# A change to a kernel

A Trainium2 kernel in raw Bass. Each change is traced through the code before it is run; then its result is given, and at the end why.

## The inputs

From the reference program:

~~~python
kernel_name = 'mk_macaron_d1_jaxref_r8_326379'
_drawn_inputs = setup_inputs
def setup_inputs(seed: int=0):
    np.random.seed(seed)
    _w = jnp.asarray
    def _L0_attn_setup():
        import jax, jax.numpy as jnp
        import numpy as np
        H = 16
        G = 4
        MAX_POS = 128
        key = jax.random.key(seed)
        ks = jax.random.split(key, 6)
        B, T, D = (8, 128, 128)
        hd = D // H
        s = 0.02
        return {'x': jax.random.normal(ks[0], (B, T, D), jnp.float32), 'Wq': jax.random.normal(ks[1], (D, D), jnp.float32) * s, 'Wk': jax.random.normal(ks[2], (hd * G, D), jnp.float32) * s, 'Wv': jax.random.normal(ks[3], (hd * G, D), jnp.float32) * s, 'Wo': jax.random.normal(ks[4], (D, D), jnp.float32) * s, 'E': jax.random.normal(ks[5], (2 * MAX_POS - 1, hd), jnp.float32) * s}
    _L0_attn_in = _L0_attn_setup()
    def _L0_ffn_setup():
        import jax, jax.numpy as jnp
        import numpy as np
        D_MODEL = 128
        M = 64
        INNER = 16
        key = jax.random.key(seed)
        ks = jax.random.split(key, 9)
        def init(k, shape, fan_in):
            bound = 1.0 / np.sqrt(fan_in)
            return jax.random.uniform(k, shape, jnp.float32, -bound, bound)
        x = jax.random.normal(ks[0], (16, 512, D_MODEL), dtype=jnp.float32)
        Win = init(ks[1], (D_MODEL, M), D_MODEL)
        bin_ = init(ks[2], (M,), D_MODEL)
        W1 = init(ks[3], (M, INNER), 1)
        b1 = init(ks[4], (M, INNER), 1)
        W2 = init(ks[5], (M, INNER), INNER)
        b2 = init(ks[6], (M,), INNER)
        Wout = init(ks[7], (M, D_MODEL), M)
        bout = init(ks[8], (D_MODEL,), M)
        return {'x': x, 'Win': Win, 'bin_': bin_, 'W1': W1, 'b1': b1, 'W2': W2, 'b2': b2, 'Wout': Wout, 'bout': bout}
    _L0_ffn_in = _L0_ffn_setup()
    _d = {'L0_attn_x': _L0_attn_in['x'], 'L0_attn_Wq': _L0_attn_in['Wq'], 'L0_attn_Wk': _L0_attn_in['Wk'], 'L0_attn_Wv': _L0_attn_in['Wv'], 'L0_attn_Wo': _L0_attn_in['Wo'], 'L0_attn_E': _L0_attn_in['E'], 'L0_ffn_Win': _L0_ffn_in['Win'], 'L0_ffn_bin_': _L0_ffn_in['bin_'], 'L0_ffn_W1': _L0_ffn_in['W1'], 'L0_ffn_b1': _L0_ffn_in['b1'], 'L0_ffn_W2': _L0_ffn_in['W2'], 'L0_ffn_b2': _L0_ffn_in['b2'], 'L0_ffn_Wout': _L0_ffn_in['Wout'], 'L0_ffn_bout': _L0_ffn_in['bout']}
    _x0 = _d['L0_attn_x']
    _d['L0_attn_x'] = jax.random.normal(jax.random.fold_in(jax.random.key(seed), 1), (2, 1024, 128), dtype=_x0.dtype)
    del _x0
    return _d
def setup_inputs(seed=0):
    import zlib
    import numpy as np
    out = dict(_drawn_inputs(seed))
    spreads = {}
    factors = {'L0_attn_Wq': 8.0,
     'L0_attn_Wk': 8.0,
     'L0_attn_Wv': 8.0,
     'L0_attn_Wo': 8.0,
     'L0_attn_E': 8.0,
     'L0_ffn_bin_': 8.0}
    for name, (base, spread) in spreads.items():
        noise = np.random.default_rng([zlib.crc32(name.encode()), seed]).standard_normal(out[name].shape)
        drawn = base * np.exp(spread * noise) if base else spread * noise
        out[name] = jnp.asarray(drawn.astype(out[name].dtype))
    for name, factor in factors.items():
        out[name] = (out[name] * factor).astype(out[name].dtype)
    return out
~~~

## The kernel

This version passes the check below. Parts that the changes do not touch are left out, as marked.

~~~python
from contextlib import ExitStack
import concourse.bass as bass
from concourse import mybir
F32 = mybir.dt.float32
BF16 = mybir.dt.bfloat16
ALU = mybir.AluOpType
ACT = mybir.ActivationFunctionType
AX_X = mybir.AxisListType.X
P = 128
B, T, D = 2, 1024, 128
H, G, HD = 16, 4, 8
REACH = 127
NE = 2 * REACH + 1
M, INNER = 64, 16
EPS = 1e-5
NT = B * T // P
QT = T // P
UNITS = B * H // 2
BANK = 512
NEAR = 3 * P
QEW = 256
SLOT = P + 4 * P * QEW + P
SETS = 3
QSETS = 5
KSETS = 2
QE_SLOTS = 4
HB = 64
Q_PART = (0, 0, 0, 1, 1, 2)
K_PART = (0, 1, 2, 0, 1, 0)
KS = HD * len(Q_PART)
KM = KS + 3
# ... lines 32 to 40 left out
             (10, 6, 11, 7, 12, 13, 8, 14, 9, 15),
             (13, 9, 14, 10, 11, 15, 12))
for made, summed, shared in zip(ACT_ORDER, DVE_ORDER, PE_UNITS):
    assert sorted(made) == list(range(shared + ACT_UNITS)) and sorted(summed) == list(range(shared, INNER))
# ... lines 45 to 51 stand in the diff
AT_SLOT = SLOTS - Q_LEAD
NORM_SLOT = SLOTS - S_LEAD - 1
XNT_SLOT = NORM_SLOT + 3
S_SLOT = XNT_SLOT + 1
# ... lines 56 to 63 left out
def rings():
# ... lines 65 to 80 left out
    for n in range(-S_LEAD, SLOTS + 2):
# ... lines 82 to 86 left out
        for t in range(4):
            if 0 <= n < SLOTS:
                t_entry(("exp", n, t), banks)
# ... lines 90 to 97 left out
                if n in (AT_SLOT + 2, AT_SLOT + 3):
                    s_next(("proj", n - AT_SLOT - 2))
            if 0 <= n + S_LEAD < SLOTS:
                s_next(("score", n + S_LEAD, t))
# ... lines 102 to 107 stand in the diff
    first = sum(RELUS[:n - RELU_SLOT])
    return ACT_ORDER[2][first:first + RELUS[n - RELU_SLOT]]
def wait(eng, sem, value):
    if value > 0:
        eng.wait_ge(sem, value)
# ... lines 113 to 118 left out
def runs_of(tiles, qt):
    out = []
    for i, kt in enumerate(tiles):
# ... lines 122 to 132 left out
    quarter = j // 2
    return quarter, quarter % 2, 4 * (quarter // 2) + 2 * (j % 2)
def macaron_attention(nc, x, w_rows, w_channels, E_t, e_masks, k_shift, b_out, out):
    with ExitStack() as ctx:
        def sb(name, shape, dt):
            return ctx.enter_context(nc.sbuf_tensor(name, shape, dt))
        def sem(name):
            return ctx.enter_context(nc.semaphore(name))
        q_rows = nc.dram_tensor("q_rows", [KS, UNITS, 2 * T], BF16, kind="Internal").ap()
        k_rows = nc.dram_tensor("k_rows", [KM, B, 2, G, T], BF16, kind="Internal").ap()
        qe_dram = nc.dram_tensor("qe_dram", [QE_SLOTS * 4, SLOT], F32, kind="Internal").ap()
        ps = ctx.enter_context(nc.psum_tensor("ps", [P, 8, BANK], F32))
        ident = sb("ident", [P, P], F32)
        x1 = sb("x1", [P, NT, D], F32)
        attn = sb("attn", [P, QT, B * D], F32)
# ... lines 148 to 154 left out
        w_chan = sb("w_chan", [P, 3 * INNER + 2 + D], F32)
# ... lines 156 to 158 left out
        kshift = sb("kshift", [2 * G * HD, 1], F32)
        bout = sb("bout", [P, D], F32)
        minus_half = sb("minus_half", [P, NT], F32)
        zeros = sb("zeros", [4 * QE_SLOTS, P], F32)
        e_mask = sb("e_mask", [P, 3], F32)
        e_rows = sb("e_rows", [P, QEW], BF16)
        bias = sb("bias", [P, SETS, 2, QT, BANK], F32)
        q_set = sb("q_set", [P, QSETS, 2, T], BF16)
        k_set = sb("k_set", [P, KSETS, 2, T], BF16)
        qe_stage = sb("qe_stage", [P, 2, QT, QEW], F32)
        q_last = sb("q_last", [P, 2, 4, 4], F32)
        probs = sb("probs", [P, 8, BANK], F32)
        score_copy = sb("score_copy", [P, 2, BANK], BF16)
# ... lines 172 to 179 stand in the diff
        w2_diag = sb("w2_diag", [P, max(PE_UNITS), P], F32)
        late_rows = sb("late_rows", [P, 3 * BANK], F32)
        room = [bias[:, i].rearrange("p h t w -> p (h t w)") for i in range(SETS)]
        used = [0] * SETS
        def part(i, cols, dt=F32):
            words = cols if dt == F32 else cols // 2
            v = room[i][:, used[i]:used[i] + words]
            used[i] += words
            assert used[i] <= 2 * QT * BANK
# ... lines 189 to 198 stand in the diff
        s_t, g_sum, g_t = [[part(1, BANK), late_rows[:, BANK * i:BANK * i + BANK]] for i in range(3)]
        norms = sb("norms", [P, 10 * NT], F32)
# ... lines 201 to 216 stand in the diff
        channels_loaded = sem("channels_loaded")
        e_loaded = sem("e_loaded")
        bout_loaded = sem("bout_loaded")
# ... lines 220 to 225 stand in the diff
        e_step = sem("e_step")
        e_ready = sem("e_ready")
        pads_written = sem("pads_written")
# ... lines 229 to 246 left out
        x_new = sem("x_new")
# ... lines 248 to 255 left out
        q_rest_by_pool = sem("q_rest_by_pool")
        k_cut_by_act = sem("k_cut_by_act")
        k_rest_by_pool = sem("k_rest_by_pool")
        v_cleared = sem("v_cleared")
        v_ready = sem("v_ready")
        q_stored = sem("q_stored")
        k_stored = sem("k_stored")
        q_loaded = [sem(f"q_loaded{s}") for s in range(QSETS)]
        k_loaded = [sem(f"k_loaded{s}") for s in range(KSETS)]
        qe_stored = [sem(f"qe_stored{q}") for q in range(4)]
        bias_loaded = [sem(f"bias_loaded{q}") for q in range(4)]
        q_last_ready = sem("q_last_ready")
        bias_fixing = sem("bias_fixing")
        bias_ready = sem("bias_ready")
        rest_cleared = sem("rest_cleared")
        t_filled = sem("t_filled")
# ... lines 272 to 278 stand in the diff
        o_copied = sem("o_copied")
        recip_ready = sem("recip_ready")
        attn_ready = sem("attn_ready")
        at_in_psum = sem("at_in_psum")
        at_by_act = sem("at_by_act")
        at_by_dve = sem("at_by_dve")
        proj_in_psum = sem("proj_in_psum")
        x2_ready = sem("x2_ready")
# ... lines 287 to 293 stand in the diff
        NORM_BANKS = ((0, 1), (4, 5), (0, 1), (1, 2), (5, 6), (0, 1))
        Q_BANKS, K_BANKS, V_BANK = ((2, 3), (4, 1)), ((0, 1), (2, 4)), (2, 1)
        FFN_S, FFN_HIDDEN = (2, 6, 7, 2), (3, 7, 5, 3)
# ... lines 297 to 302 left out
        def wait_bank(eng, entry):
            before = entry[2]
            if before is not None:
                eng.wait_ge(t_freed if before[0] == "t" else s_freed, before[1] + 1)
        @block.sync
        def _(sp):
            for c in range(2):
                sp.dma_start(x_in[c], x_dram[:, 8 * c:8 * c + 8, :]).then_inc(x_loaded[c], 16)
            sp.wait_ge(consts_ready, 3)
            sp.dma_start(qe_dram[:, 0:P], zeros[:]).then_inc(pads_written, 16)
            sp.dma_start(qe_dram[:, SLOT - P:SLOT], zeros[:]).then_inc(pads_written, 16)
            sp.dma_start(k_rows[KS:KM].rearrange("r b v g t -> (r b v g) t"), ones).then_inc(pads_written, 16)
            def store_q(b, i):
                for r in range(len(Q_PART)):
                    if Q_PART[r] == i:
                        dst = q_rows[HD * r:HD * r + HD, QT * b:QT * b + QT, :].rearrange("d u (h t) -> d (u h) t", h=2)
                        sp.dma_start(dst, q_split[b][:, i, :]).then_inc(q_stored, 16)
            def store_k(b, i):
                for r in range(len(K_PART)):
                    if K_PART[r] == i:
                        dst = k_rows[HD * r:HD * r + HD, b].rearrange("d v g t -> d (v g) t")
                        sp.dma_start(dst, k_split[b][:, i, :]).then_inc(k_stored, 16)
            def load_q(u):
                if u >= QSETS:
                    sp.wait_ge(t_filled, T_DONE[u - QSETS])
                s = u % QSETS
# ... lines 329 to 340 stand in the diff
                sp.wait_ge(t_freed, qe_done(QT * u + 2 * quarter + 1))
                wait(sp, bias_loaded[quarter], 16 * (u - QE_SLOTS + 1))
# ... lines 343 to 362 stand in the diff
            sp.wait_ge(q_stored, PARTS_STORED)
            load_q(0)
            load_q(1)
            for quarter in range(2):
                store_qe(0, quarter)
            for i in range(3):
                sp.wait_ge(k_split_step, (1, 3, 4)[i])
                store_k(0, i)
            for quarter in range(2, 4):
                store_qe(0, quarter)
# ... lines 373 to 419 stand in the diff
            sp.wait_ge(out_stored, 64)
        @block.gpsimd
        def _(pool):
            pool.memset(ident[:], 0.0).then_inc(ident_zero, 1)
# ... lines 424 to 432 stand in the diff
            pool.memset(v_all[:, :, :, :, HD:HD + 1], 1.0).then_inc(v_cleared, 1)
            def rstd_of(r):
                for c in range(2):
                    cols = slice(QT * (r % B) + 4 * c, QT * (r % B) + 4 * c + 4)
# ... lines 437 to 439 left out
            def x_biased_of(b, src):
                bout_all = bout[:].rearrange("p (o d) -> p o d", o=1).broadcast_to([P, QT, D])
                pool.tensor_tensor(x_biased[b], src, bout_all, ALU.add).then_inc(x_biased_ready, 1)
            pool.wait_ge(bout_loaded, 16)
            pool.tensor_scalar(bout[:], bout[:], 0.5, None, ALU.mult).then_inc(bout_halved, 1)
            pool.wait_ge(bout_halved, 1)
            pool.wait_ge(rows_loaded, 16)
            for dst, a, b in ((wq, at_q, at_k), (wk, at_k, at_v)):
                pool.tensor_copy(dst.rearrange("p (d h) -> p d h", d=HD), w_row[:, a:b].rearrange("p (h d) -> p d h", d=HD)
# ... lines 449 to 455 left out
            pool.wait_ge(ident_ready, 1)
            for j in range(max(PE_UNITS)):
                pool.tensor_scalar(w2_diag[:, j, :], ident[:], w2_c[:, j:j + 1], None, ALU.mult).then_inc(diag_ready, 1)
            rstd_of(2)
            def keep_last(u, quarter):
                h, half = quarter % 2, quarter // 2
                pool.wait_ge(t_freed, qe_done(QT * u + 2 * quarter + 1))
                wait(pool, bias_fixing, 3 * (4 * (u - 2) + quarter + 1))
                pool.tensor_copy(q_last[:, u % 2, quarter, :],
                                 qe_stage[:, h, 4 * half:4 * half + 4, NE - 1:NE].rearrange("p t o -> p (t o)")
                                 ).then_inc(q_last_ready, 1)
            def fix(u, quarter):
                h, half = quarter % 2, quarter // 2
                rows = bias[:, u % SETS, h, 4 * half:4 * half + 4, :]
                left, right = rows[:, :, 0:P], rows[:, :, 2 * P:NEAR]
                kept = q_last[:, u % 2, quarter, :].rearrange("p (t o) -> p t o", o=1)
                left, edge = (left[:, 1:4], left[:, 0]) if half == 0 else (left, right[:, 3])
                right, kept = (right, kept) if half == 0 else (right[:, 0:3], kept[:, 0:3])
                number = 4 * u + quarter
                pool.wait_ge(bias_loaded[quarter], 16 * u + 16)
                pool.affine_select(out=left, in_=left, compare_op=ALU.is_ge, fill=0.0, base=-1,
                                   pattern=[[0, left.shape[1]], [1, P]], channel_multiplier=-1).then_inc(bias_fixing, 1)
                pool.memset(edge, 0.0).then_inc(bias_fixing, 1)
                pool.wait_ge(q_last_ready, number + 1)
                pool.tensor_tensor(right, right, kept.broadcast_to([P, right.shape[1], P]), ALU.subtract
                                   ).then_inc(bias_fixing, 1)
# ... lines 482 to 490 stand in the diff
                                                           (k_split, k32, k_rest, k_cut_by_act, k_rest_by_pool)):
                    pool.wait_ge(cut, 1)
                    pool.tensor_tensor(rest[1], value[1], parts[1][:, 0, :], ALU.subtract).then_inc(rest_made, 1)
            def last_parts():
                for parts, rest, cut, rest_made in ((q_split, q_rest, q_cut_by_act, q_rest_by_pool),
                                                    (k_split, k_rest, k_cut_by_act, k_rest_by_pool)):
                    pool.wait_ge(cut, 2)
                    pool.tensor_tensor(parts[1][:, 2, :], rest[1], parts[1][:, 1, :], ALU.subtract).then_inc(rest_made, 1)
            for quarter in range(4):
                keep_last(0, quarter)
            rstd_of(3)
            for quarter in range(4):
# ... lines 503 to 536 stand in the diff
            rstd_of(5)
            pool.wait_ge(t_filled, T_DONE[UNITS - 2])
            x_biased_of(1, x1[:, QT:2 * QT, :])
        @block.scalar
        def _(act):
            def xn_t_copy(r):
                b = r % B
                act.wait_ge(xnt_in_psum, 2 * r + 1)
                act.copy(xn_t[b][:, 0:BANK], ps[:, NORM_BANKS[r][0], :]).then_inc(xnt_by_act, 1)
                if r == 0:
                    act.wait_ge(xnt_in_psum, 2)
                    act.copy(xn_t[b][:, BANK:T], ps[:, NORM_BANKS[r][1], :]).then_inc(xnt_by_act, 1)
            def s_copy(r):
                act.wait_ge(s_in_psum, r + 1)
                act.activation(s_t[r % B], ps[:, FFN_S[r], :], ACT.Identity, bias=bin_c).then_inc(s_by_act, 1)
            def relus(r, order):
                if order:
                    act.wait_ge(s_by_act, r + 1)
                    if r == 2:
                        for quarter in range(4):
                            act.wait_ge(qe_stored[quarter], 16 * UNITS)
                        act.wait_ge(q_last_ready, 4 * UNITS)
# ... lines 559 to 577 left out
            def shift_k(b):
                for c in range(2):
                    act.wait_ge(k_in_psum, 2 * b + c + 1)
                    act.activation(k32[b][:, c * BANK:(c + 1) * BANK], ps[0:2 * G * HD, K_BANKS[b][c], :], ACT.Identity,
                                   bias=kshift[:, 0:1]).then_inc(k_shifted, 1)
            def cut(i):
                for parts, value, rest, done, rest_made in ((q_split, q32, q_rest, q_cut_by_act, q_rest_by_pool),
# ... lines 585 to 587 left out
                    else:
                        act.wait_ge(*((q_scaled, 4) if parts is q_split else (k_shifted, 4)))
# ... lines 590 to 593 left out
            act.dma_start(e_rev[:, 0:NE], E_t).then_inc(e_loaded, 16)
            act.dma_start(e_mask[:], e_masks).then_inc(e_loaded, 16)
            act.dma_start(kshift[:], k_shift.rearrange("(h d) o -> d h o", d=HD), allow_slow_non_contiguous=True).then_inc(e_loaded, 16)
# ... lines 597 to 608 left out
            def stage_qe(j):
                number, from_bank, _ = T_AT["qe", j]
                u = j // QT
                quarter, h, qt = qe_tile(j % QT)
                act.wait_ge(t_filled, number + 1)
                wait(act, qe_stored[quarter], 16 * u)
                wait(act, q_last_ready, 4 * (u - 1) + quarter + 1)
                act.copy(qe_stage[:, h, qt:qt + 2, :].rearrange("p t w -> p (t w)"), ps[:, from_bank, :]).then_inc(t_freed, 1)
            def exponents(n, t):
                number, from_bank, _ = T_AT["exp", n, t]
                act.wait_ge(t_filled, number + 1)
                if t == 0:
                    wait(act, pv_done, n - 1)
                act.activation(probs[:, 4 * (n % 2) + t, :], ps[:, from_bank, :], ACT.Exp).then_inc(t_freed, 1)
            def copy_out(u):
                act.wait_ge(pv_done, QT * u + QT)
                if u:
                    act.wait_ge(s_filled, S_AT["out", u - 1][0] + 1)
                act.copy(o_raw[:], ps[:, OUT_BANK, :]).then_inc(o_copied, 1)
            def attention_rows(c):
                number, from_bank, _ = T_AT["at", c]
                act.wait_ge(t_filled, number + 1)
                dst = at_t[:, c * BANK:(c + 1) * BANK].rearrange("p (t e q) -> p e t q", t=4, e=2)
                act.copy(dst, ps[:, from_bank, :].rearrange("p (e t q) -> p e t q", e=2, t=4)).then_inc(t_freed, 1)
# ... lines 633 to 663 left out
            act.copy(dst, ps[:, 0, :].rearrange("p (e t q) -> p e t q", e=2, t=4)).then_inc(at_by_act, 1)
# ... lines 665 to 668 left out
        def _(dve):
            def layer_norm(r, src):
                f, b = r // B, r % B
                def statistics(c):
                    if f == 0 and c == 0:
                        dve.wait_ge(x_loaded[b], 16)
                    if f > 0:
                        if r == 4:
                            dve.wait_ge(s_freed, S_AT["proj", c][0] + 1)
                        else:
                            dve.wait_ge(*((x_new, 2 * b + c + 1) if f == 1 else (x2_ready, c + 1)))
                    for t in range(4 * c, 4 * c + 4):
                        dve.bn_stats(stats[:, QT * b + t, :], src[:, t, :]).then_inc(stats_ready, 1)
# ... lines 682 to 692 left out
                for t in range(QT):
                    if t % 4 == 0:
                        dve.wait_ge(rstd_ready, 2 * r + t // 4 + 1)
                    dve.tensor_scalar(xn[b][:, t, :], src[:, t, :], mean_var[:, QT * b + t, 0:1],
                                      rstd[:, QT * b + t:QT * b + t + 1], ALU.subtract, ALU.mult).then_inc(xn_ready, 1)
            def xn_t_copy(r):
                b = r % B
                dve.wait_ge(xnt_in_psum, 2 * r + 2)
                dve.tensor_copy(xn_t[b][:, BANK:T], ps[:, NORM_BANKS[r][1], :]).then_inc(xnt_by_dve, 1)
            def hidden_sum(r):
                b = r % B
                dve.wait_ge(s_by_act, r + 1)
                for i, j in enumerate(DVE_ORDER[r]):
# ... lines 706 to 720 left out
                    if i == 0:
                        if r >= B:
                            dve.wait_ge(g_ready, r - 1)
                        dve.tensor_scalar(g_sum[b], unit, w2_c[:, j:j + 1], None, ALU.mult).then_inc(g_step, 1)
                    else:
                        dve.wait_ge(g_step, n)
                        dve.scalar_tensor_tensor(out=g_sum[b], in0=unit, scalar=w2_c[:, j:j + 1],
                                                 in1=g_sum[b], op0=ALU.mult, op1=ALU.add).then_inc(g_step, 1)
# ... lines 729 to 734 left out
            def residual(r, dst):
                b = r % B
                dve.wait_ge(x_biased_ready, r + 1)
                for c in range(2):
                    dve.wait_ge(y_in_psum, 2 * r + c + 1)
                    dve.scalar_tensor_tensor(out=flat(dst[:, 4 * c:4 * c + 4, :]), in0=ps[:, FFN_OUT[r][c], :], scalar=0.5,
                                             in1=flat(x_biased[b][:, 4 * c:4 * c + 4, :]),
                                             op0=ALU.mult, op1=ALU.add).then_inc(x_new, 1)
            def split(parts, value, rest, step):
                dve.tensor_copy(parts[0][:, 0, :], value[0]).then_inc(step, 1)
                dve.wait_ge(step, 1)
                dve.tensor_tensor(rest[0], value[0], parts[0][:, 0, :], ALU.subtract).then_inc(step, 1)
# ... lines 747 to 749 left out
                dve.tensor_tensor(parts[0][:, 2, :], rest[0], parts[0][:, 1, :], ALU.subtract).then_inc(step, 1)
# ... lines 751 to 770 left out
            dve.tensor_copy(e_rev[:, NE:QEW], e_rev[:, NE - 1:NE]).then_inc(e_step, 1)
            dve.wait_ge(e_step, 1)
            dve.tensor_scalar(e_rel, e_rev, e_rev[:, 0:1], None, ALU.subtract).then_inc(e_step, 1)
# ... lines 774 to 776 left out
            dve.tensor_tensor(e_rest, e_rel, e_part[:, 0, :], ALU.subtract).then_inc(e_step, 1)
# ... lines 778 to 780 left out
            dve.tensor_tensor(e_part[:, 2, :], e_rest, e_part[:, 1, :], ALU.subtract).then_inc(e_step, 1)
            dve.wait_ge(e_step, 6)
            dve.tensor_scalar(e_rows[:], e_part[:, 0, :], e_mask[:, 0:1], None, ALU.mult).then_inc(e_ready, 1)
            for i in (1, 2):
                dve.wait_ge(e_ready, i)
                dve.scalar_tensor_tensor(out=e_rows[:], in0=e_part[:, i, :], scalar=e_mask[:, i:i + 1], in1=e_rows[:],
                                         op0=ALU.mult, op1=ALU.add).then_inc(e_ready, 1)
# ... lines 788 to 795 left out
            def score_max(sc, t):
                number, from_bank, _ = S_AT["score", sc, t]
                u, s, par = sc // QT, sc // QT % SETS, sc // QT % 2
                h, qt, _ = score_tile(sc, t)
                tile = QT * h + qt
                dve.wait_ge(s_filled, number + 1)
                if t < 2:
                    if qt % 4 == 0:
                        dve.wait_ge(bias_ready, 4 * u + 2 * (qt // 4) + h + 1)
                    if sc:
                        dve.wait_ge(s_freed, S_AT["score", sc - 1, t][0] + 1)
                    dve.tensor_tensor_reduce(score_copy[:, t, :], ps[:, from_bank, :], bias[:, s, h, qt, :], 1.0, -3.0e38,
                                             ALU.add, ALU.max, near_max[:, par, tile:tile + 1]).then_inc(s_freed, 1)
                else:
                    dve.tensor_reduce(far_max[:, par, tile:tile + 1], ps[:, from_bank, :], AX_X, ALU.max).then_inc(s_freed, 1)
# ... lines 811 to 830 stand in the diff
                o = ps[:, from_bank, :].rearrange("p (h c t j) -> p h c t j", h=2, c=2, t=4)
                dve.reciprocal(o_recip[:].rearrange("p a (t o) -> p a t o", o=1),
                               ps[:, from_bank, :].rearrange("p (a t j) -> p a t j", a=4, t=4)[:, :, :, HD:HD + 1]
                               ).then_inc(recip_ready, 1)
# ... lines 835 to 840 stand in the diff
                    dve.tensor_tensor(dst, o[:, h, :, :, 0:HD], r[:, h].broadcast_to([P, 2, 4, HD]),
                                      ALU.mult).then_inc((attn_ready, s_freed)[h], 1)
            def add_attention(b, c, from_bank, done):
                cols = flat(x1_of[b][:, 4 * c:4 * c + 4, :])
                dve.tensor_tensor(cols, ps[:, from_bank, :], cols, ALU.add).then_inc(done, 1)
            def slot(n):
                for t in range(4):
                    if t == 3:
# ... lines 849 to 852 left out
                        if n in (AT_SLOT + 2, AT_SLOT + 3):
                            number, from_bank, _ = S_AT["proj", n - AT_SLOT - 2]
                            dve.wait_ge(s_filled, number + 1)
                            add_attention(0, n - AT_SLOT - 2, from_bank, s_freed)
# ... lines 857 to 862 left out
                if n == NORM_SLOT:
                    dve.wait_ge(t_filled, T_DONE[UNITS - 3])
# ... lines 865 to 875 left out
            dve.tensor_copy(dst, ps[:, 1, :].rearrange("p (e t q) -> p e t q", e=2, t=4)).then_inc(at_by_dve, 1)
# ... lines 877 to 886 left out
        def _(pe):
# ... lines 888 to 912 left out
            def widen(r):
                b = r % B
                pe.wait_ge(g_ready, r + 1)
                for t in range(QT):
                    rows = slice(M * (t // 4), M * (t // 4) + M)
# ... lines 918 to 939 left out
            pe.wait_ge(ident_ready, 1)
# ... lines 941 to 954 left out
            def qe(j):
                entry = T_AT["qe", j]
                u, s, g = j // QT, j // QT % QSETS, j % 2
                quarter, h, qt = qe_tile(j % QT)
                rows = slice(HB * g, HB * g + KS)
                if j % QT == 0:
                    pe.wait_ge(q_loaded[s], 16 * Q_LOADS * (u // QSETS + 1))
                wait_bank(pe, entry)
# ... lines 963 to 965 left out
                last.then_inc(t_filled, 1)
            def scores(sc, t, g):
                entry = S_AT["score", sc, t]
                u = sc // QT
                s, ks = u % QSETS, u // 2 % KSETS
                h, qt, tiles = score_tile(sc, t)
                rows = slice(HB * g, HB * g + KS)
                runs = runs_of(tiles, qt)
                if sc % (2 * QT) == 0 and t == 0:
                    pe.wait_ge(k_loaded[ks], 16 * K_LOADS * (u // 2 // KSETS + 1))
                wait_bank(pe, entry)
# ... lines 977 to 979 left out
            def exponents(n, t):
                entry = T_AT["exp", n, t]
                u, kt = n // QT, n % QT
                s, qs, ks = u % SETS, u % QSETS, u // 2 % KSETS
                g, half = t % 2, t // 2
                wait_bank(pe, entry)
                out_all = ps[:, entry[1], :].rearrange("p (h q) -> p h q", h=2)
                rows = slice(HB * g, HB * g + 64)
# ... lines 988 to 997 left out
                rows = slice(HB * g, HB * g + KM)
                queries = q_set[rows, qs, :, :].rearrange("p h (t e q) -> p h t e q", e=2, q=64)
                cut = min(max(kt - 4 * half, 0), 4)
                for variant, a, b in ((1, 0, cut), (0, cut, 4)):
                    if a < b:
                        yield pe.matmul(out_all[:, :, 64 * a:64 * b].rearrange("p h (t q) -> p h t q", q=64),
                                        k_set[rows, ks, variant, P * kt:P * kt + P],
                                        queries[:, :, 4 * half + a:4 * half + b, g, :], start=first, stop=True,
                                        skip_group_check=True)
                        first = False
            def weigh(n):
                u, kt = n // QT, n % QT
                if kt == 0:
                    wait(pe, o_copied, u)
                pe.wait_ge(t_freed, T_AT["exp", n, 3][0] + 1)
                for t in range(4):
                    last = pe.matmul(ps[32 * t:32 * t + 32, OUT_BANK, :], v_all[:, u // QT, u // 2 % G, kt, :],
                                     probs[:, 4 * (n % 2) + t, :], start=(kt == 0), stop=(kt == QT - 1))
                last.then_inc(pv_done, 1)
# ... lines 1017 to 1024 stand in the diff
                pe.wait_ge(o_copied, u + 1)
                for c in range(4):
                    last = pe.transpose(ps[:, entry[1], P * c:P * c + P], o_raw[:, P * c:P * c + P], ident[:])
                last.then_inc(s_filled, 1)
            def attention_t(b, c, to_bank, done):
                for chunk in range(4):
                    last = pe.transpose(ps[:, to_bank, P * chunk:P * chunk + P],
                                        attn[:, 4 * c + chunk, b * D:b * D + D], ident[:])
                last.then_inc(done, 1)
            def project_out(c, to_bank, done):
                for t in range(4 * c, 4 * c + 4):
                    last = pe.matmul(ps[:, to_bank, P * (t % 4):P * (t % 4) + P],
                                     at_t[:, P * t:P * t + P], wo, start=True, stop=True)
                last.then_inc(done, 1)
            def together(n, t):
# ... lines 1040 to 1052 left out
                if last_turned is not None:
                    last_turned.then_inc(t_filled, 1)
                if last_scored is not None:
                    last_scored.then_inc(s_filled, 1)
            def slot(n):
                if Q_FIRST <= n + Q_LEAD < SLOTS:
                    qe(n + Q_LEAD)
                if n == AT_SLOT:
                    pe.wait_ge(attn_ready, QT)
                    pe.wait_ge(s_freed, S_AT["out", QT - 1][0] + 1)
                if n in (AT_SLOT, AT_SLOT + 1):
                    entry = T_AT["at", n - AT_SLOT]
# ... lines 1065 to 1071 stand in the diff
                        if 1 <= n <= SLOTS:
                            weigh(n - 1)
                        if (n + M_LEAD) % QT == 0 and 0 <= n + M_LEAD < SLOTS:
                            max_to_rows((n + M_LEAD) // QT)
                        if n % QT == 1 and n > QT:
                            outputs_to_rows(n // QT - 1)
                        if n in (AT_SLOT + 2, AT_SLOT + 3):
                            c = n - AT_SLOT - 2
                            pe.wait_ge(t_freed, T_AT["at", c][0] + 1)
                            entry = S_AT["proj", c]
                            wait_bank(pe, entry)
                            project_out(c, entry[1], s_filled)
# ... lines 1084 to 1094 left out
                if n == XNT_SLOT:
                    pe.wait_ge(s_freed, S_AT["max", UNITS - 1][0] + 1)
# ... lines 1097 to 1114 left out
            pe.wait_ge(attn_ready, UNITS)
            pe.wait_ge(s_freed, S_AT["out", UNITS - 1][0] + 1)
# ... lines 1117 to 1138 left out
    for base in (0, HB):
# ... lines 1140 to 1160 left out
~~~

## The check

Each version is built for the chip and then run in the instruction-level simulator with its race detector on. The run must end, and the outputs must be finite and agree with the reference within bounds. A version can fail by a data race, a semaphore race, a deadlock, NaN or inf, wrong values, a read of memory that it has not written, or a refusal by the build. The simulator fills memory that was never written with NaN and refuses most reads of bytes that still belong to an earlier tile.

## Change 1, to the kernel above

~~~diff
--- before.py
+++ after.py
@@ -45,7 +45,7 @@
 ACT_FIRST = 11
 PE_FIRST = sum(j < PE_UNITS[1] for j in ACT_ORDER[1][:ACT_FIRST])
 S_LEAD = 11
-Q_LEAD = 26
+Q_LEAD = 27
 M_LEAD = 3
 Q_FIRST = 16
 SLOTS = UNITS * QT
@@ -102,6 +102,8 @@
     return t_at, s_at
 T_AT, S_AT = rings()
 T_DONE = [T_AT["exp", QT * u + QT - 1, 3][0] + 1 for u in range(UNITS)]
+T_LOW_BIAS = [T_AT["exp", QT * u + 4, 3][0] + 1 for u in range(UNITS)]
+T_LOW_KEYS = [T_AT["exp", QT * u + 3, 3][0] + 1 for u in range(UNITS)]
 def relus_of(n):
     if not RELU_SLOT <= n < SUM_SLOT:
         return ()
@@ -172,8 +174,10 @@
         near_max = sb("near_max", [P, 2, 2 * QT], F32)
         far_max = sb("far_max", [P, 2, 2 * QT], F32)
         row_max = sb("row_max", [P, 2 * QT], F32)
-        neg_max = sb("neg_max", [2 * QT, P], F32)
-        neg_part = sb("neg_part", [2 * QT, 3, P], BF16)
+        max_rest = sb("max_rest", [P, 2 * QT], F32)
+        max_part = sb("max_part", [P, 3, 2 * QT], BF16)
+        max_row = sb("max_row", [3 * 2 * QT, P], BF16)
+        ident16 = sb("ident16", [P, P], BF16)
         o_raw = sb("o_raw", [P, BANK], F32)
         o_recip = sb("o_recip", [P, 4, 4], F32)
         at_t = sb("at_t", [P, T], F32)
@@ -189,10 +193,13 @@
             return v if dt == F32 else v.bitcast(dt)
         def tiles(i, cols=QT * D):
             return part(i, cols).rearrange("p (t d) -> p t d", d=D)
+        def flat_of(v):
+            return v.rearrange("p t d -> p (t d)")
         def parts3(i):
             return part(i, 3 * T, BF16).rearrange("p (s t) -> p s t", s=3)
-        xn, xn_t, x_biased = [tiles(1), tiles(2)], [part(1, T), part(2, T)], [tiles(1), tiles(2)]
         x_in = [tiles(0), tiles(2)]
+        xn, xn_t, x_biased = [tiles(1), None], [part(1, T), None], [tiles(1), tiles(2)]
+        xn[1], xn_t[1] = tiles(2), part(2, T)
         hidden = qe_stage[:, 0].rearrange("p t w -> p (t w)").rearrange("p (j t) -> p j t", j=4)
         hidden_dve = part(1, ACT_UNITS * BANK).rearrange("p (j t) -> p j t", j=ACT_UNITS)
         hidden_own, h_pre = part(1, BANK), part(1, BANK)
@@ -201,16 +208,17 @@
         stats = norms[:, 0:6 * NT].rearrange("p (t s) -> p t s", t=NT)
         mean_var = norms[:, 6 * NT:8 * NT].rearrange("p (t s) -> p t s", t=NT)
         var_eps, rstd = norms[:, 8 * NT:9 * NT], norms[:, 9 * NT:]
-        e_rev = part(2, QEW)
+        e_rev, e_room = part(2, QEW), part(2, 7 * QEW)
         ones = part(0, 2 * BANK, BF16)[0:3 * QT * B, :]
-        q_split = [parts3(0), parts3(2)]
-        k_split = [v[0:2 * G * HD] for v in (parts3(0), parts3(2))]
-        e_room = q_split[1].rearrange("p s t -> p (s t)").bitcast(F32)
+        q_split = [parts3(0), late_rows[:].bitcast(BF16).rearrange("p (s t) -> p s t", s=3)]
+        k_split = [parts3(0)[0:2 * G * HD],
+                   attn[:].rearrange("p t d -> p (t d)")[:, 0:3 * BANK].bitcast(BF16)
+                   .rearrange("p (s t) -> p s t", s=3)[0:2 * G * HD]]
         e_rel, e_rest = e_room[:, 0:QEW], e_room[:, QEW:2 * QEW]
         e_part = e_room[:, 2 * QEW:4 * QEW].bitcast(BF16)[:, 0:3 * QEW].rearrange("p (s w) -> p s w", s=3)
-        q32 = [v.rearrange("p t d -> p (t d)") for v in xn]
-        q_rest = [v.rearrange("p t d -> p (t d)") for v in x_in]
-        k32 = [v.rearrange("p t d -> p (t d)")[0:2 * G * HD, :] for v in x_biased]
+        q32 = [flat_of(v) for v in xn]
+        q_rest = [flat_of(x_in[0]), part(2, T)]
+        k32 = [v[0:2 * G * HD, :] for v in (flat_of(x_biased[0]), part(2, T))]
         k_rest = [v[0:2 * G * HD, :] for v in xn_t]
         x_loaded = [sem(f"x_loaded{c}") for c in range(2)]
         rows_loaded = sem("rows_loaded")
@@ -220,6 +228,7 @@
         w_sorted_ready = sem("w_sorted_ready")
         ident_zero = sem("ident_zero")
         ident_ready = sem("ident_ready")
+        ident16_ready = sem("ident16_ready")
         consts_ready = sem("consts_ready")
         diag_ready = sem("diag_ready")
         bout_halved = sem("bout_halved")
@@ -272,7 +281,6 @@
         t_freed = sem("t_freed")
         s_filled = sem("s_filled")
         s_freed = sem("s_freed")
-        row_max_ready = sem("row_max_ready")
         max_step = sem("max_step")
         max_rows_placed = sem("max_rows_placed")
         pv_done = sem("pv_done")
@@ -287,7 +295,7 @@
         out_stored = sem("out_stored")
         x_dram = x.rearrange("(t p) d -> p t d", p=P)
         out_dram = out.rearrange("(t p) d -> p t d", p=P)
-        Q_LOADS, K_LOADS = 2, 2
+        Q_LOADS, K_LOADS = 2, 4
         PARTS_STORED = 16 * len(Q_PART)
         def qe_done(j):
             return T_AT["qe", j][0] + 1
@@ -329,12 +337,14 @@
                 for base in (0, HB):
                     sp.dma_start(q_set[base:base + KS, s, :, :].rearrange("p h t -> p (h t)"), q_rows[:, u, :]
                                  ).then_inc(q_loaded[s], 16)
-            def load_k(group):
+            def load_k(group, half):
                 if group >= KSETS:
-                    sp.wait_ge(t_filled, T_DONE[2 * (group - KSETS) + 1])
+                    before = 2 * (group - KSETS) + 1
+                    sp.wait_ge(t_filled, (T_LOW_KEYS, T_DONE)[half][before])
                 s = group % KSETS
+                keys = slice(BANK * half, BANK * half + BANK)
                 for base in (0, HB):
-                    sp.dma_start(k_set[base:base + KM, s, :, :], k_rows[:, group // G, :, group % G, :]
+                    sp.dma_start(k_set[base:base + KM, s, :, keys], k_rows[:, group // G, :, group % G, keys]
                                  ).then_inc(k_loaded[s], 16)
             def store_qe(u, quarter):
                 h, half = quarter % 2, quarter // 2
@@ -343,20 +353,20 @@
                 z = 4 * (u % QE_SLOTS) + quarter
                 dst = qe_dram[z, P:P + 4 * P * QEW].rearrange("(t p w) -> p t w", p=P, w=QEW)
                 sp.dma_start(dst, qe_stage[:, h, 4 * half:4 * half + 4, :]).then_inc(qe_stored[quarter], 16)
-            def load_skewed(u, quarter):
-                h, half = quarter % 2, quarter // 2
-                sp.wait_ge(qe_stored[quarter], 16 * u + 16)
+            def load_skewed(u, half):
                 if u >= SETS:
-                    sp.wait_ge(t_filled, T_DONE[u - SETS])
-                z = 4 * (u % QE_SLOTS) + quarter
-                src = bass.AP(qe_dram.tensor, z * SLOT + P - 1, [[QEW - 1, P], [P * QEW, 4], [1, NEAR]])
-                sp.dma_start(bias[:, u % SETS, h, 4 * half:4 * half + 4, 0:NEAR], src).then_inc(bias_loaded[quarter], 16)
+                    sp.wait_ge(t_filled, (T_LOW_BIAS, T_DONE)[half][u - SETS])
+                for h in range(2):
+                    quarter = 2 * half + h
+                    sp.wait_ge(qe_stored[quarter], 16 * u + 16)
+                    z = 4 * (u % QE_SLOTS) + quarter
+                    src = bass.AP(qe_dram.tensor, z * SLOT + P - 1, [[QEW - 1, P], [P * QEW, 4], [1, NEAR]])
+                    sp.dma_start(bias[:, u % SETS, h, 4 * half:4 * half + 4, 0:NEAR], src).then_inc(bias_loaded[quarter], 16)
             def max_rows(u):
-                sp.wait_ge(max_step, 3 * u + 3)
+                sp.wait_ge(s_freed, S_AT["max", u][0] + 1)
                 for base in (0, HB):
-                    for i in range(3):
-                        row = base + KS + i
-                        sp.dma_start(q_set[row:row + 1, u % QSETS, :, :], neg_part[:, i, :]).then_inc(max_rows_placed, 16)
+                    row = base + KS
+                    sp.dma_start(q_set[row:row + 3, u % QSETS, :, :], max_row[:]).then_inc(max_rows_placed, 16)
             for i in range(3):
                 sp.wait_ge(q_split_step, (1, 3, 4)[i])
                 store_q(0, i)
@@ -373,47 +383,51 @@
             sp.wait_ge(pads_written, 48)
             sp.wait_ge(k_stored, PARTS_STORED)
             load_skewed(0, 0)
+            load_k(0, 0)
+            load_k(0, 1)
             load_skewed(0, 1)
-            load_k(0)
-            load_skewed(0, 2)
-            load_skewed(0, 3)
             for quarter in range(4):
                 store_qe(1, quarter)
             load_q(2)
             sp.wait_ge(g_ready, 2)
             sp.wait_ge(v_in_psum, 1)
-            for quarter in range(4):
-                load_skewed(1, quarter)
+            load_skewed(1, 0)
+            load_skewed(1, 1)
             load_q(3)
-            load_k(1)
+            load_k(1, 0)
+            load_k(1, 1)
             for quarter in range(4):
                 store_qe(2, quarter)
+            sp.wait_ge(x_new, 4)
+            load_skewed(2, 0)
             max_rows(0)
             for i in range(3):
                 sp.wait_ge(*((q_cut_by_act, i + 1) if i < 2 else (q_rest_by_pool, 2)))
                 store_q(1, i)
                 sp.wait_ge(*((k_cut_by_act, i + 1) if i < 2 else (k_rest_by_pool, 2)))
                 store_k(1, i)
-            sp.wait_ge(q_stored, 2 * PARTS_STORED)
-            sp.wait_ge(k_stored, 2 * PARTS_STORED)
             sp.wait_ge(v_in_psum, 2)
-            for quarter in range(4):
-                load_skewed(2, quarter)
+            load_skewed(2, 1)
+            store_qe(3, 0)
             for v in range(UNITS):
                 if v % 2 == 0 and 4 <= v + 2 < UNITS:
-                    load_k((v + 2) // 2)
-                for quarter in range(4):
-                    if quarter == 2 and v + 4 < UNITS:
-                        load_q(v + 4)
-                    if 1 <= v and v + 2 < UNITS:
-                        load_skewed(v + 2, quarter)
+                    load_k((v + 2) // 2, 1)
+                if 1 <= v and v + 2 < UNITS:
+                    load_skewed(v + 2, 1)
+                if v + 4 < UNITS:
+                    load_q(v + 4)
                 if v + 3 < UNITS:
-                    for quarter in range(3):
-                        store_qe(v + 3, quarter)
+                    store_qe(v + 3, 1)
+                    store_qe(v + 3, 2)
+                if v % 2 == 1 and v + 3 < UNITS:
+                    load_k((v + 3) // 2, 0)
+                if v + 3 < UNITS:
+                    load_skewed(v + 3, 0)
+                    store_qe(v + 3, 3)
                 if v + 1 < UNITS:
                     max_rows(v + 1)
-                if v + 3 < UNITS:
-                    store_qe(v + 3, 3)
+                if v + 4 < UNITS:
+                    store_qe(v + 4, 0)
             for c in range(4):
                 sp.wait_ge(x_new, 4 + c + 1)
                 sp.dma_start(out_dram[:, 4 * c:4 * c + 4, :], xn[c // 2][:, 4 * (c % 2):4 * (c % 2) + 4, :]).then_inc(out_stored, 16)
@@ -424,9 +438,11 @@
             pool.wait_ge(ident_zero, 1)
             pool.affine_select(out=ident[:], in_=ident[:], compare_op=ALU.not_equal, fill=1.0, base=0,
                                pattern=[[-1, P]], channel_multiplier=1).then_inc(ident_ready, 1)
+            pool.wait_ge(ident_ready, 1)
+            pool.tensor_copy(ident16[:], ident[:]).then_inc(ident16_ready, 1)
             pool.memset(minus_half[:], -0.5).then_inc(consts_ready, 1)
             pool.memset(zeros[:], 0.0).then_inc(consts_ready, 1)
-            pool.memset(ones, 1.0).then_inc(consts_ready, 1)
+            pool.memset(ones, -1.0).then_inc(consts_ready, 1)
             pool.wait_ge(consts_ready, 3)
             pool.memset(v_all[:], 0.0).then_inc(v_cleared, 1)
             pool.wait_ge(v_cleared, 1)
@@ -482,9 +498,9 @@
                 pool.wait_ge(bias_fixing, 3 * number + 3)
                 pool.affine_select(out=right, in_=right, compare_op=ALU.is_ge, fill=0.0, base=-1,
                                    pattern=[[0, right.shape[1]], [-1, P]], channel_multiplier=1).then_inc(bias_ready, 1)
-            def clear_rest(i):
-                pool.memset(bias[:, i, :, :, NEAR:BANK], 0.0).then_inc(rest_cleared, 1)
-                pool.wait_ge(rest_cleared, i + 1)
+            def clear_rest(i, half):
+                pool.memset(bias[:, i, :, 4 * half:4 * half + 4, NEAR:BANK], 0.0).then_inc(rest_cleared, 1)
+                pool.wait_ge(rest_cleared, 2 * i + half + 1)
             def rests_of_parts():
                 pool.wait_ge(v_in_psum, B)
                 for parts, value, rest, cut, rest_made in ((q_split, q32, q_rest, q_cut_by_act, q_rest_by_pool),
@@ -503,34 +519,42 @@
                 keep_last(1, quarter)
             pool.wait_ge(q_stored, PARTS_STORED)
             pool.wait_ge(k_stored, PARTS_STORED)
-            clear_rest(0)
+            for half in range(2):
+                clear_rest(0, half)
             for quarter in range(4):
                 fix(0, quarter)
             pool.wait_ge(g_ready, 2)
             pool.wait_ge(v_in_psum, 1)
             pool.wait_ge(k_split_step, 4)
-            clear_rest(1)
+            for half in range(2):
+                clear_rest(1, half)
             for quarter in range(4):
                 fix(1, quarter)
             rests_of_parts()
             for quarter in range(4):
                 keep_last(2, quarter)
+            pool.wait_ge(x_new, 4)
+            clear_rest(2, 0)
+            for quarter in range(2):
+                fix(2, quarter)
             last_parts()
-            pool.wait_ge(q_stored, 2 * PARTS_STORED)
-            pool.wait_ge(k_stored, 2 * PARTS_STORED)
-            clear_rest(2)
-            for quarter in range(4):
-                fix(2, quarter)
+            pool.wait_ge(q_rest_by_pool, 2)
+            pool.wait_ge(k_rest_by_pool, 2)
+            clear_rest(2, 1)
+            keep_last(3, 0)
             for v in range(UNITS):
-                ahead = 1 <= v and v + 2 < UNITS
-                for quarter in range(4):
-                    if v + 3 < UNITS:
+                if v + 3 < UNITS:
+                    keep_last(v + 3, 1)
+                if v + 2 < UNITS:
+                    for quarter in range(2, 4):
+                        fix(v + 2, quarter)
+                if v + 3 < UNITS:
+                    for quarter in range(2, 4):
                         keep_last(v + 3, quarter)
-                    if ahead and quarter == 0:
-                        fix(v + 2, 0)
-                        fix(v + 2, 1)
-                    if ahead and quarter in (1, 2):
-                        fix(v + 2, quarter + 1)
+                    for quarter in range(2):
+                        fix(v + 3, quarter)
+                if v + 4 < UNITS:
+                    keep_last(v + 4, 0)
             pool.wait_ge(t_filled, T_DONE[UNITS - 3])
             rstd_of(4)
             x_biased_of(0, x1[:, 0:QT, :])
@@ -811,20 +835,22 @@
             def unit_max(u):
                 par = u % 2
                 dve.wait_ge(s_freed, S_AT["score", QT * u + QT - 1, 3][0] + 1)
-                dve.tensor_tensor(row_max[:], near_max[:, par, :], far_max[:, par, :], ALU.max).then_inc(row_max_ready, 1)
+                if u:
+                    dve.wait_ge(s_filled, S_AT["max", u - 1][0] + 1)
+                dve.tensor_tensor(row_max[:], near_max[:, par, :], far_max[:, par, :], ALU.max).then_inc(max_step, 1)
+                dve.wait_ge(max_step, 5 * u + 1)
+                dve.tensor_copy(max_part[:, 0, :], row_max[:]).then_inc(max_step, 1)
+                dve.wait_ge(max_step, 5 * u + 2)
+                dve.tensor_tensor(max_rest[:], row_max[:], max_part[:, 0, :], ALU.subtract).then_inc(max_step, 1)
+                dve.wait_ge(max_step, 5 * u + 3)
+                dve.tensor_copy(max_part[:, 1, :], max_rest[:]).then_inc(max_step, 1)
+                dve.wait_ge(max_step, 5 * u + 4)
+                dve.tensor_tensor(max_part[:, 2, :], max_rest[:], max_part[:, 1, :], ALU.subtract).then_inc(max_step, 1)
             def max_parts(u):
                 number, from_bank, _ = S_AT["max", u]
-                rows = ps[0:2 * QT, from_bank, 0:P]
                 dve.wait_ge(s_filled, number + 1)
-                wait(dve, max_rows_placed, 96 * u)
-                dve.tensor_scalar(neg_part[:, 0, :], rows, -1.0, None, ALU.mult).then_inc(max_step, 1)
-                dve.wait_ge(max_step, 3 * u + 1)
-                dve.scalar_tensor_tensor(out=neg_max[:], in0=rows, scalar=-1.0, in1=neg_part[:, 0, :], op0=ALU.mult,
-                                         op1=ALU.subtract).then_inc(s_freed, 1)
-                dve.wait_ge(s_freed, number + 1)
-                dve.tensor_copy(neg_part[:, 1, :], neg_max[:]).then_inc(max_step, 1)
-                dve.wait_ge(max_step, 3 * u + 2)
-                dve.tensor_tensor(neg_part[:, 2, :], neg_max[:], neg_part[:, 1, :], ALU.subtract).then_inc(max_step, 1)
+                wait(dve, max_rows_placed, 32 * u)
+                dve.tensor_copy(max_row[:], ps[0:3 * 2 * QT, from_bank, 0:P]).then_inc(s_freed, 1)
             def normalise(u):
                 number, from_bank, _ = S_AT["out", u]
                 dve.wait_ge(s_filled, number + 1)
@@ -835,6 +861,9 @@
                 r = o_recip[:].rearrange("p (h c) (t o) -> p h c t o", h=2, o=1)
                 dve.wait_ge(recip_ready, u + 1)
                 b = u // QT
+                if u == 0:
+                    dve.wait_ge(k_stored, 2 * PARTS_STORED)
+                    dve.wait_ge(k_rest_by_pool, 2)
                 for h in range(2):
                     cols = D * b + HD * (2 * (u % QT) + h)
                     dst = attn[:].rearrange("p (t c) d -> p c t d", c=2)[:, :, :, cols:cols + HD]
@@ -1017,8 +1046,10 @@
             def max_to_rows(u):
                 entry = S_AT["max", u]
                 wait_bank(pe, entry)
-                pe.wait_ge(row_max_ready, u + 1)
-                pe.transpose(ps[0:2 * QT, entry[1], 0:P], row_max[:], ident[:]).then_inc(s_filled, 1)
+                pe.wait_ge(ident16_ready, 1)
+                pe.wait_ge(max_step, 5 * u + 5)
+                pe.matmul(ps[0:3 * 2 * QT, entry[1], 0:P], max_part[:].rearrange("p s c -> p (s c)"), ident16[:],
+                          start=True, stop=True).then_inc(s_filled, 1)
             def outputs_to_rows(u):
                 entry = S_AT["out", u]
                 wait_bank(pe, entry)
@@ -1065,7 +1096,7 @@
                     wait_bank(pe, entry)
                     attention_t(0, n - AT_SLOT, entry[1], t_filled)
                 if 0 <= n < SLOTS and n % QT == 0:
-                    pe.wait_ge(max_rows_placed, 96 * (n // QT + 1))
+                    pe.wait_ge(max_rows_placed, 32 * (n // QT + 1))
                     pe.wait_ge(bias_ready, 4 * (n // QT) + 4)
                 for t in range(4):
                     if t == 3:
~~~

### Trace

1. Hunks in order.
 - `Q_LEAD` 26→27 also moves `AT_SLOT` from 102 to 101.
 - `T_LOW_BIAS` and `T_LOW_KEYS` are new `t_filled` thresholds.
 - `neg_max`/`neg_part` go; `max_rest`, `max_part`, `max_row`, `ident16` come.
 - Rooms are re-laid: `q_split[1]` on `late_rows`, `k_split[1]` on `attn`; `e_room`, `q_rest[1]`, `k32[1]` in room 2.
 - `ident16_ready` is added, `row_max_ready` removed; `K_LOADS` becomes 4.
 - SP: `load_k` and `load_skewed` by halves, `max_rows` by 2 DMAs, new order, waits on `q_stored`/`k_stored` at `2 * PARTS_STORED` removed.
 - Pool: `ident16`, `ones` = -1, `clear_rest` by halves, new order, the same two waits removed.
 - DVE: split before the transpose, two new waits in `normalise(0)`. PE: matmul in `max_to_rows`, count 32.

2. Lead. `Q_FIRST` is 16 and the first slot is -11; -11+27 = 16, so the first ring `qe` is tile 16. The last is tile 127 at slot 100, and AT entries take 101 and 102, proj 103 and 104. Tile 32 (unit 4) runs at slot 5, after `load_q(4)` in trip v=0, which has no wait. Tile 40 runs at slot 13; `load_q(5)` waits `T_DONE[0]`, slot 7. The ring body is partly left out, but it uses the same names. No cycle here.

3. Max path. `max_part` [128, 3, 16] flattened is 48 columns; against `ident16` it gives 48 rows by 128 columns of fp32 in PSUM, exact for bf16 values. `max_row[:]` has 48·128 = 6144 elements; `q_set[row:row + 3, ...]` has 3·2·1024 = 6144, in order part, h, qt, query. The sign moved into `ones` = -1. All legal for DVE, PE and DMA. `ident16` is written by Pool and PE waits `ident16_ready`.

4. Max semaphores. `max_step` grows by 5 a unit; waits 5u+1..5u+4 on DVE, 5u+5 on PE. Overwriting `max_part` waits `s_filled` of max u-1. `max_row` is overwritten after `max_rows_placed` 32u, the whole total of two DMAs per unit. PE waits 32(u+1). For slot reuse, `load_q(u)` waits `T_DONE[u-5]` and comes earlier on SP than `max_rows(u)`. Closed.

5. Space. Per-partition tensors: 512+768 B leave, 64+96+256+256 B arrive, a decrease. Room 2: x_in[1] 0–1023, x_biased[1] 1024–2047, xn[1] 2048–3071, xn_t[1] 3072–4095, e_rev 4096–4351, e_room 4352–6143, q_rest[1] 6144–7167, k32[1] 7168–8191. Total 8192 meets the assert exactly.

6. Halves of set 2. Low tiles (qt 0–3) cover words 0–2047 and 4096–6143: x_in[1], x_biased[1], e_rev, e_room. High tiles cover xn[1], xn_t[1], q_rest[1], k32[1]. Is the low half free at `x_new` 4? `residual(1)` is the last reader of `x_biased[1]`, and E is consumed before any `qe_stored`. The high half waits `q_rest_by_pool` 2, `k_rest_by_pool` 2 and `v_in_psum` 2. Those follow the last reads of rests and values. Closed.

7. Early reuse. `T_LOW_BIAS` is the end of key tile 4; near query tiles of key tile 5 are 4–6, so low bias rows are finished (lines 988–997, which hold the reads, are left out; the 384-word band supports it). `T_LOW_KEYS` ends key tile 3, so keys 0–511 are finished for that unit; scores ran 11 slots ahead. `k_loaded` goes 4·16 = 64 per group, matching `K_LOADS`.

8. Order on Pool and SP, v=0. SP: load_q(4), store_qe(3,1) (tile 27, slot 0), store_qe(3,2) (slot 2), load_skewed(3,0) (slot 4), store_qe(3,3) (slot 4), max_rows(1) (slot 5), store_qe(4,0) (tile 33, slot 6). Pool: keep_last(3,1), fix(2,2..3), keep_last(3,2..3), fix(3,0..1), keep_last(4,0). Quarters stay in rising order, so `bias_ready`, `bias_fixing` and `q_last_ready` counts hold. Middle trip v=5: load_k(4,0) waits slot 43, load_skewed(8,0) slot 44, max_rows(6) slot 45. At v=15 every guarded call is skipped. No cycle.

9. `k_split[1]` on `attn`. `normalise(0)` waits `k_stored` at 2·96 = 192 before writing `attn`. Every batch-1 key load comes after that: group 4 waits `t_filled` of unit 5, which lies behind the DVE's freed output of unit 0. So `k_rows` is also covered.

10. What went with the removed `q_stored` wait? Before, SP waited `q_stored` at 192 ahead of the unit loop. That wait ordered `store_q(1, i)`, which writes `q_rows[:, 8:16, :]`, before `load_q(8)`, which reads `q_rows[:, 8, :]`. Now `load_q` has only `sp.wait_ge(t_filled, T_DONE[u - QSETS])`. At v=4 that is `T_DONE[3]`. The complete SP stream waits `q_stored` only at `PARTS_STORED` = 96, before `load_q(0)`.

11. Does another wait carry it? `T_DONE[3]` reaches back through PE and DVE to `k_stored` 192 in `normalise(0)`. That counts the six-per-batch key stores, separate DMAs on a separate semaphore. `q_rest_by_pool` says the parts were made, not stored. The Trainium skill's DMA page says completion is not FIFO per issuing engine and that a DMA reading an earlier DMA's bytes must wait on that DMA's semaphore. So issue order on SP does not order the query stores. Left-out lines on other engines could hold such a wait; none printed does.

12. Second place, `late_rows`. The same stores read `q_split[1]` there. Later `s_copy(3)` writes `s_t[1]`, whose first 512 words alias `q_split[1]` part 0; its printed wait is only `s_in_psum`. Earlier the aliasing did not exist. Here too, no printed wait requires `q_stored` 192. The earlier use, round 1, is ordered by data: batch-1 queries derive from `x_new` 4, after `g_t[1]` was consumed.

13. Weighing. Arithmetic, space, counts and progress hold. The remaining fault is `q_stored` for batch 1: a DRAM write and read at `load_q(8)` first, then SBUF reuse at `s_copy(3)`. In time the stores finish long before, so values would likely be right, and only the detector would object. Its treatment of DMAs on one queue is the uncertainty: if completion of the later key stores counts as covering earlier ones, the `k_stored` wait closes both. On the skill's rule it does not, so the forecast is a data race.

Verdict before the run: it fails with a data race (chance of passing: 42 in 100).

### Result

The version failed with a semaphore race.

~~~text
SemaphoreRace: The program ends on core 0 but no engine of the core is ordered after these semaphore increments. Wait for each on core 0 before the program ends (a plain Pool drain also waits for Pool's own DMAs):
  semaphore $148 q_stored: SP (I-146) (incremented it to 112), SP (I-147) (incremented it to 128), SP (I-148) (incremented it to 144), 2 more, and last SP (I-160) (incremented it to 192)
~~~

## Trying a fix

Steps 10 and 11 found this fault: the message's `q_stored` increments to 112 through 192, its list shortened by "2 more", are batch 1's six query stores, and SP's only wait stops at 96. This repair counts 192 before `load_q(8)`; ordering step 12's later reuse of `late_rows` follows from it.

~~~diff
--- before.py
+++ after.py
@@ -334,4 +334,6 @@
                 if u >= QSETS:
                     sp.wait_ge(t_filled, T_DONE[u - QSETS])
+                if u == QT:
+                    sp.wait_ge(q_stored, 2 * PARTS_STORED)
                 s = u % QSETS
                 for base in (0, HB):
~~~

SP now observes all twelve query stores before the first read of batch 1's `q_rows`. Through `q_loaded` and PE's order, the reuse of `late_rows` in round 3 should follow too. The stores were issued before the unit loop, so no cycle arises, and no space or count changes. `k_stored` keeps its wait in `normalise(0)`. The main risk is a race hidden behind this message, for instance in the earlier half loads of `bias`. Chance of passing: 77 in 100.

The patched version passed the check.

The pass confirms that the new wait closes the reported increments and shows no second fault behind them; the patched version was not run on a chip. It cures the fault: SP waits where batch 1's `q_rows` are first read, and all of the change's early half loads stay. Later SP work now also waits for those stores. The order of the `late_rows` reuse rests partly on left-out lines of PE and ACT.

## Why change 1 failed

The rule that decides the case is the message's own: before the program ends, some engine must be ordered after every semaphore increment of a DMA. Before the change, SP and Pool each ran `wait_ge(q_stored, 2 * PARTS_STORED)`, which met it and also put the batch-1 stores ahead of `load_q(8)`. The change deleted both. `k_stored` lost the same two waits but kept a cover, the new one in `normalise(0)`.

On a chip, the DMA page says a DMA reading what an earlier one wrote needs a wait on its semaphore. The stores are issued far ahead of `load_q(8)`, so actual corruption is unlikely; not run.

The trace in hindsight. Steps 10 and 11 found the cause. Step 13 went wrong in naming the failure: "On the skill's rule it does not, so the forecast is a data race". It treated the missing wait only as a missing order for `load_q(8)` and `s_copy(3)`. Steps 11 and 12 had noted that no printed wait takes `q_stored` to 192, but step 13 did not conclude that the increments themselves are left open at the end, which is a failure of its own. The check lists "a semaphore race" apart from "a data race". The run reported no race on `q_rows` or `late_rows`, so it does not confirm either pair.

Step 12's second place, `late_rows`, is likely behind the wait in the patched version too: unit 8's load precedes the work that `s_copy(3)` depends on, though part of that path is left out.

Step 9 rests on a dependency chain from the DVE's `k_stored` wait to the key load. The patched version adds no wait there and passed, so the check raised nothing against it.

To carry over. When a change removes a wait on a semaphore that DMAs raise, recount its total increments against the largest value still awaited anywhere: any of a DMA's left over that no engine is ordered after in another way fail this check as a semaphore race at the program's end. Look also for later readers of the bytes such a DMA wrote and later writers of the bytes it read that nothing else orders.
